# A change to a kernel

A Trainium2 kernel in Tile. Each change is traced through the code before it is run; then its result is given, and at the end why.

## The kernel

This version passes the check below. Parts that the changes do not touch are left out, as marked.

~~~python
from contextlib import ExitStack
import numpy as np
import concourse.bass as bass
import concourse.tile as tile
from concourse import mybir
from concourse.masks import make_identity
from concourse._compat import with_exitstack
F32 = mybir.dt.float32
F32R = mybir.dt.float32r
I32 = mybir.dt.int32
U32 = mybir.dt.uint32
AF = mybir.ActivationFunctionType
ALU = mybir.AluOpType
AX = mybir.AxisListType
PSUM = bass.MemoryType.PSUM
DRAM = bass.MemoryType.DRAM
P = 128
B, T, C = 4, 512, 512
NC = C // P
NT = T // P
# ... lines 21 to 26 left out
E, I = 8, 512
NI = I // P
CAP = B * T
BLK = 256
NBLK = 2 * B * T // BLK + E - 1
DUMP = E * CAP
ROWS_MOE = DUMP + BLK
W1W = NC * 2 * P
WEW = W1W + C
ALPHA = 1.702
HEADS, GROUPS, KVC = 16, 4, 128
HPG = HEADS // GROUPS
SCALE = KVC ** -0.5
MASKED = -1.0e30
INTER = 1408
NFF = INTER // P
RECIP_SCALE = -float(np.log(2.0)) / 2**23
RECIP_BIAS = float(np.log(2.0)) * (127.0 - 0.0430)
_COLS = [
# ... lines 46 to 51 left out
    ("b1", E * 2 * NI),
    ("gate_b", 1),
    ("gate_s", NFF),
    ("up_s", NFF),
# ... lines 56 to 71 left out
def block_kernel(ctx: ExitStack, tc: tile.TileContext, a: dict, out: bass.AP):
    nc = tc.nc
    const = ctx.enter_context(tc.tile_pool(name="const", bufs=1))
    dram = ctx.enter_context(tc.tile_pool(name="dram", bufs=1, space=DRAM))
    def banks(stack, name, **tags):
        assert sum(tags.values()) <= 8
        pool = stack.enter_context(
            tc.tile_pool(name=name, bufs=1, space=PSUM, reuse_waits="tile")
        )
        return lambda tag, name: pool.tile([P, 512], F32, tag=tag, name=name, bufs=tags[tag])
    def put_hi(eng, hi, src):
        if eng == "a":
            nc.scalar.copy(hi, src)
        elif eng == "v":
            nc.vector.tensor_copy(hi, src)
        else:
            nc.gpsimd.tensor_scalar(hi, src, 1.0, 1.0, ALU.mult, ALU.mult)
    def put_lo(eng, lo, src, hi):
        e = nc.vector if eng == "v" else nc.gpsimd
        e.tensor_tensor(lo, src, hi.bitcast(F32), ALU.subtract)
# ... lines 92 to 95 left out
    cols = const.tile([P, NCOLS], F32, name="cols")
    nc.sync.dma_start(out=cols, in_=a["cols"])
    rows = const.tile([P, NROWS], F32, name="rows")
    nc.scalar.dma_start(out=rows, in_=a["rows"].partition_broadcast(P))
    def col(name, i=0, n=1):
        lo = _COL[name][0] + i
        return cols[:, lo : lo + n]
# ... lines 103 to 105 left out
    ident = const.tile([P, P], F32, name="ident")
    make_identity(nc, ident)
    ones = const.tile([P, P], F32, name="ones")
    nc.gpsimd.memset(ones, 1.0)
    def triangle(name, op, step):
        t = const.tile([P, P], F32, name=name)
        nc.gpsimd.affine_select(out=t, in_=ones, compare_op=op, fill=0.0, base=0,
                                pattern=[[step, P]], channel_multiplier=-step)
        return t
# ... lines 115 to 137 stand in the diff
    decay = const.tile([P, 4 * NC, B], F32, name="decay")
    nc.vector.tensor_tensor(
        decay,
        ew.unsqueeze(2).to_broadcast([P, 4 * NC, B]),
        tf_dec.unsqueeze(1).to_broadcast([P, 4 * NC, B]),
        ALU.mult,
    )
    negA = const.tile([P, NH], F32, name="negA")
    nc.scalar.activation(negA, row("A_log"), AF.Exp)
    nc.vector.tensor_scalar(negA, negA, -1.0, None, ALU.mult)
    def scratch(name, shape):
        return dram.tile(shape, F32, name=name)
    x1d = [scratch(f"x1d_{b}", [P, NC, T]) for b in range(B)]
    gd = {(l, b): scratch(f"gd{l}_{b}", [P, NC, T]) for l in range(4) for b in range(B)}
    wxd = [scratch(f"wxd_{m}", [P, 2, NC, P]) for m in range(NCV)]
    wzd = [scratch(f"wzd_{j}", [P, 2, NC, ZW]) for j in range(NZ)]
    wod = [scratch(f"wod_{k}", [P, 2, C]) for k in range(NDI // 2)]
    b1d = scratch("b1d", [E, P, 2 * NI])
    hsd = scratch("hsd", [ROWS_MOE, C])
    ysd = scratch("ysd", [NBLK * BLK, C])
    late = {}
    for name, n in (("wk", GROUPS), ("wv", NC), ("wq", HEADS), ("wd", HEADS),
                    ("fg", NFF), ("fu", NFF), ("fd", NFF)):
        for i in range(n):
            late[name, i] = scratch(f"{name}d_{i}", [P, 2, 512])
    keep = ctx.enter_context(tc.tile_pool(name="moe_keep", bufs=1, reuse_waits="tile"))
    early = ctx.enter_context(ExitStack())
    wk = early.enter_context(tc.tile_pool(name="wkv", bufs=1, reuse_waits="tile"))
    class Row:
        pass
    def gate_unit(ls, b, cc):
        n = len(ls)
        kt = wk.tile([P, T], F32, tag="kt", name="kt", bufs=2)
        nc.sync.dma_start(out=kt, in_=a["fT"][cc * P : (cc + 1) * P, b, :])
        def weights(name, u):
            e = wk.tile([P, 2, T], F32, tag=name, name=name)
            if u is None:
# ... lines 175 to 177 left out
            nc.scalar.activation(e[:, 0, :], e[:, 1, :], AF.Exp)
# ... lines 179 to 181 left out
        f = wk.tile([P, 2, 2, T], F32, tag="wf", name="wf")
        r = wk.tile([P, 2, T], F32, tag="wr", name="wr")
        for i, l in enumerate(ls):
            lc = l * NC + cc
            d1 = decay[:, lc, b : b + 1]
            db = d1.to_broadcast([P, T])
# ... lines 188 to 191 left out
            nc.vector.scalar_tensor_tensor(
                f[:, :, i, : T - 1], r[:, :, 1:], d1, f[:, :, i, : T - 1], ALU.mult, ALU.add
            )
            eu = weights("eu", col("wkv_u", lc))
# ... lines 196 to 198 left out
        nc.scalar.activation(
            q, den.bitcast(I32), AF.Exp, scale=RECIP_SCALE, bias=c_log[:, b : b + 1]
        )
        nc.gpsimd.tensor_tensor(den, den, q, ALU.mult)
        nc.gpsimd.tensor_tensor(num, num, q, ALU.mult)
        nc.scalar.activation(q, den, AF.Square, scale=c_inv[:, b : b + 1], bias=1.0)
        nc.scalar.activation(q, q, AF.Square, bias=0.5)
        nc.vector.scalar_tensor_tensor(
            num, den, c_two[:, b : b + 1], num, ALU.subtract, ALU.mult
        )
        for i, l in enumerate(ls):
            g = wk.tile([P, T], F32, tag="g", name="g", bufs=2)
            nc.vector.scalar_tensor_tensor(g, r[:, i, :], 0.75, f[:, 1, i, :], ALU.add, ALU.mult)
            nc.sync.dma_start(out=gd[l, b][:, cc, :], in_=g)
    todo = [((0,), 0, cc) for cc in range(NC)]
    todo += [((0, 1), 1, cc) for cc in range(NC)]
    todo += [((1,), 0, cc) for cc in range(NC)]
    todo += [((0, 1), b, cc) for b in range(2, B) for cc in range(NC)]
    todo += [((2, 3), b, cc) for b in range(B) for cc in range(NC)]
    def pump(n=1):
        for _ in range(n):
            if todo:
                gate_unit(*todo.pop(0))
    def load_gate(pool, l, b, cc, bufs=2):
        g = pool.tile([P, T], F32, tag="gl", name="gl", bufs=bufs)
        nc.sync.dma_start(out=g, in_=gd[l, b][:, cc, :])
        return g
    def gated(th, x, g):
# ... lines 227 to 240 stand in the diff
        bank = banks(ph, "ps_ssm", inp=2, seg=2, tp=2, acc=2)
        pump(NC)
        b1s = wp.tile([P, E, 2, NI], F32, name="b1s")
        b1v = col("b1", 0, E * 2 * NI).rearrange("p (e g j) -> p e g j", e=E, g=2)
        nc.vector.tensor_scalar(b1s[:, :, 0, :], b1v[:, :, 0, :], ALPHA, None, ALU.mult)
        nc.vector.tensor_scalar(b1s[:, :, 1, :], b1v[:, :, 1, :], 1.0, None, ALU.add)
        nc.sync.dma_start(out=b1d.rearrange("e p f -> p e f"), in_=b1s.rearrange("p e g j -> p e (g j)"))
        zero = wp.tile([P, P], F32, name="zero")
        nc.gpsimd.memset(zero, 0.0)
        gw = wp.tile([P, NC, E], F32, name="gw")
        nc.sync.dma_start(out=gw, in_=a["gate_wT"])
        before = wp.tile([P, E, E], F32, name="before")
        nc.gpsimd.memset(before, 1.0)
# ... lines 254 to 260 stand in the diff
        wdt = wp.tile([P, 2, NC * NH], F32R, name="wdt")
        raw_split(wdt, a["wdt"], NC * NH, "a", "v")
        def conv_weights(b, m):
            w = wp.tile([P, 2, NC * P], F32R, tag="wx", name="wx", bufs=3)
            if b == 0:
                raw_split(w, a["wx"][m], NC * P, "a", "g")
                nc.sync.dma_start(out=wxd[m].rearrange("p a k c -> p a (k c)"), in_=w.bitcast(F32))
            else:
                nc.sync.dma_start(out=w.bitcast(F32), in_=wxd[m].rearrange("p a k c -> p a (k c)"))
            return w.rearrange("p a (k c) -> p a k c", c=P)
        def z_weights(b, j, t2):
            w = wp.tile([P, 2, NC * ZW], F32R, tag="wz", name="wz", bufs=2)
# ... lines 273 to 278 left out
        def out_weights(fresh, k2):
            w = wp.tile([P, 2, C], F32, tag="wo", name="wo", bufs=2)
            if fresh:
                nc.sync.dma_start(out=w, in_=a["wo"][:, k2 * 2 : k2 * 2 + 2, :])
                for k in range(2):
                    nc.scalar.activation(
                        w[:, k, :], w[:, k, :], AF.Copy, scale=col("norm_w", k2 * 2 + k)
# ... lines 286 to 290 left out
        def time_steps(h):
            w = wdt.rearrange("p a (k h) -> p a k h", h=NH)
            pt = bank("inp", "pt")
            for k in range(NC):
                mm3(pt[:NH, :], (w[:, 0, k, :], w[:, 1, k, :]), (h[:, 0, k, :], h[:, 1, k, :]),
                    k == 0, k == NC - 1)
            dtT = sm.tile([NH, T], F32, tag="rowsT", name="dtT")
            nc.scalar.copy(dtT, pt[:NH, :])
            pdt = bank("inp", "pdt")
            for t in range(NT):
                nc.tensor.transpose(
                    pdt[:, t * NH : (t + 1) * NH], dtT[:, t * P : (t + 1) * P], ident[:NH, :NH]
                )
            n = NT * NH
            def small(name):
                return sm.tile([P, n], F32, tag=name, name=name)
            v = small("dtv")
            nc.vector.tensor_tensor(
                v.rearrange("p (t h) -> p t h", h=NH),
                pdt[:, :n].rearrange("p (t h) -> p t h", h=NH),
                row("dt_bias").unsqueeze(1).to_broadcast([P, NT, NH]),
                ALU.add,
            )
            z = small("dtz")
            nc.vector.scalar_tensor_tensor(z, v, -1.0, v, ALU.mult, ALU.min)
            nc.scalar.activation(z, z, AF.Exp)
            w = small("dtw")
            nc.vector.tensor_scalar(w, z, 2.0, None, ALU.add)
            nc.vector.reciprocal(w, w)
            nc.vector.tensor_tensor(w, w, z, ALU.mult)
            w2 = small("dtw2")
            nc.vector.tensor_tensor(w2, w, w, ALU.mult)
            p = small("dtp")
# ... lines 324 to 333 left out
            nc.vector.tensor_tensor(
                dA, dt, negA.unsqueeze(1).to_broadcast([P, NT, NH]), ALU.mult
            )
            return dt, dA
        def conv_chunk(h, b, m):
            w = conv_weights(b, m)
            pc = bank("inp", "pc")
# ... lines 341 to 343 left out
            acc = sm.tile([P, T], F32, tag="cv", name="cv", bufs=2)
            nc.scalar.activation(
                acc, pc, AF.Identity, bias=col("conv_b", m), scale=col("conv_w", m * KC + KC - 1)
            )
            for s in range(1, KC):
                nc.vector.scalar_tensor_tensor(
                    acc[:, s:],
                    pc[:, : T - s],
                    col("conv_w", m * KC + KC - 1 - s),
# ... lines 353 to 357 left out
            res = sm.tile([P, T], F32, tag=tag, name=f"xc{m}", bufs=bufs)
            nc.scalar.activation(res, acc, AF.Silu)
            return res
        def z_gates(h, b, t2):
            zs = sm.tile([P, 2, DI], F32, tag="zs", name="zs", bufs=2)
            for j in range(NZ):
                w = z_weights(b, j, t2)
                pz = bank("inp", "pz").rearrange("p (t c) -> p t c", c=ZW)
                for i in range(2):
                    tok = slice((t2 * 2 + i) * P, (t2 * 2 + i + 1) * P)
                    for k in range(NC):
                        mm3(pz[:, i, :], (h[:, 0, k, tok], h[:, 1, k, tok]),
                            (w[:, 0, k, :], w[:, 1, k, :]), k == 0, k == NC - 1)
                nc.scalar.activation(zs[:, :, j * ZW : (j + 1) * ZW], pz, AF.Silu)
            return zs
        def heads(ap16, hh):
# ... lines 374 to 471 stand in the diff
            n = min(n, zfill)
            if n:
                zfill -= n
                nc.sync.dma_start(
                    out=hsd[zfill * P : (zfill + n) * P, :].rearrange("(p n) (k c) -> p (n k) c", p=P, c=P),
                    in_=zero.unsqueeze(1).to_broadcast([P, n * NC, P]),
                )
        def project(b):
            h = sm.tile([P, 2, NC, T], F32R, tag="h", name="h")
            for cc in range(NC):
                xg = sm.tile([P, T], F32, tag="xg", name="xg", bufs=2)
                nc.sync.dma_start(out=xg, in_=a["xT"][cc * P : (cc + 1) * P, b, :])
                hf = gated(xg, xg, load_gate(sm, 0, b, cc))
                put_hi("a", h[:, 0, cc, :], hf)
                put_lo("g", h[:, 1, cc, :], hf, h[:, 0, cc, :])
            v = Row()
            v.Bc = conv_chunk(h, b, NDI)
            v.Cc = conv_chunk(h, b, NDI + 1)
            v.dt, v.dA = time_steps(h)
# ... lines 491 to 496 left out
        def tile_in(v, t):
            tok = slice(t * P, (t + 1) * P)
            pe = bank("tp", "pe")
            for i, m in enumerate((tri_le, tri_gt, ones)):
# ... lines 501 to 504 left out
            nc.scalar.activation(v.ex.rearrange("p a h -> p (a h)"), pe[:, : 3 * NH], AF.Exp)
            pcb = bank("tp", "pcb")
            nc.tensor.matmul(pcb[:, :P], lhsT=v.Bc[:, tok], rhs=v.Cc[:, tok], start=True, stop=True)
            nc.tensor.transpose(pcb[:, P : 2 * P], v.Bc[:, tok], ident)
# ... lines 509 to 511 left out
            nc.scalar.copy(v.bt, pcb[:, P : 2 * P])
# ... lines 513 to 515 left out
            for hh in range(2):
                pxt = bank("tp", "pxt")
                for j in range(4):
                    nc.tensor.transpose(
                        pxt[:, j * P : (j + 1) * P], v.xc[hh * 4 + j][:, tok], ident
# ... lines 521 to 527 left out
                v.xdt.append(xdt)
                if t < NT - 1:
# ... lines 530 to 533 left out
                    v.xdd.append(xdd)
        def tile_half(v, t, hh):
            tok = slice(t * P, (t + 1) * P)
            first, last = t == 0, t == NT - 1
            ch = slice(hh * 512, (hh + 1) * 512)
            y, xdt = v.y[:, ch], v.xdt[hh]
            pyd = bank("acc", "pyd")
            for q in range(2):
                h0 = hh * 8 + q * 4
                r = sm.tile([P, 4, P], F32, tag="r", name="r", bufs=2)
                for i in range(4):
                    nc.scalar.activation(
                        r[:, i, :], tri_le, AF.Copy, scale=v.dA[:, t, h0 + i : h0 + i + 1]
# ... lines 547 to 556 left out
                for i in range(4):
                    hd = slice((q * 4 + i) * HD, (q * 4 + i + 1) * HD)
# ... lines 559 to 562 left out
            if not first:
                pyo = bank("acc", "pyo")
                nc.tensor.matmul(pyo, lhsT=v.Cc[:, tok], rhs=v.st[hh], start=True, stop=True)
# ... lines 566 to 568 left out
            if not last:
# ... lines 570 to 572 left out
                if first:
                    nc.scalar.copy(st, pst)
# ... lines 575 to 583 left out
        def tile_out(b, t, y, ss):
            tok = slice(t * P, (t + 1) * P)
# ... lines 586 to 592 left out
            for _ in range(3):
# ... lines 594 to 596 left out
            nc.scalar.activation(y, y, AF.Copy, scale=rs)
            yT = sm.tile([P, NDI, P], F32, tag="yT", name="yT")
            for hh in range(2):
                pyt = bank("tp", "pyt")
                for j in range(4):
                    c0 = (hh * 4 + j) * P
                    nc.tensor.transpose(pyt[:, j * P : (j + 1) * P], y[:, c0 : c0 + P], ident)
                nc.scalar.copy(
# ... lines 605 to 611 left out
                    nc.tensor.matmul(
                        po[:, m, :],
                        lhsT=wo[:, k % 2, m * P : (m + 1) * P],
                        rhs=yT[:, k, :],
                        start=(k == 0 and m == 0),
                        stop=(k == NDI - 1 and m == NC - 1),
                    )
            xs = sm.tile([P, NC, P], F32, tag="xs", name="xs")
# ... lines 620 to 625 stand in the diff
        next(parts)
        pump(2)
        done = None
        ahead = None
# ... lines 630 to 645 stand in the diff
                    ahead = next(parts)
            if b + 1 < B:
# ... lines 648 to 654 stand in the diff
        def small(name, shape):
            return sm.tile([P, *shape], F32, name=name)
        n_e = small("n_e", [E])
        nc.vector.tensor_tensor(n_e, base, first_row, ALU.subtract)
        steps = small("steps", [CAP // BLK])
        nc.gpsimd.iota(steps, pattern=[[BLK, CAP // BLK]], base=0, channel_multiplier=0,
                       allow_small_or_imprecise_dtypes=True)
        full = small("full", [E, CAP // BLK])
        nc.vector.tensor_tensor(
            full,
            n_e.unsqueeze(2).to_broadcast([P, E, CAP // BLK]),
            steps.unsqueeze(1).to_broadcast([P, E, CAP // BLK]),
            ALU.is_gt,
        )
        nb = small("nb", [E])
        nc.vector.tensor_reduce(nb, full, AX.X, ALU.add)
        upto = small("upto", [E, E])
        nc.gpsimd.memset(upto, 1.0)
        nc.gpsimd.affine_select(out=upto, in_=upto, compare_op=ALU.is_ge, fill=0.0, base=0,
                                pattern=[[1, E], [-1, E]], channel_multiplier=0)
        nc.vector.tensor_tensor(upto, upto, nb.unsqueeze(1).to_broadcast([P, E, E]), ALU.mult)
        cum = small("cum", [E])
        nc.vector.tensor_reduce(cum, upto, AX.X, ALU.add)
        ib = small("ib", [NBLK])
        nc.gpsimd.iota(ib, pattern=[[1, NBLK]], base=0, channel_multiplier=0,
                       allow_small_or_imprecise_dtypes=True)
        past = small("past", [NBLK, E])
        nc.vector.tensor_tensor(
            past,
            ib.unsqueeze(2).to_broadcast([P, NBLK, E]),
            cum.unsqueeze(1).to_broadcast([P, NBLK, E]),
            ALU.is_ge,
        )
        who = small("who", [2, NBLK])
        nc.vector.tensor_reduce(who[:, 0, :], past, AX.X, ALU.add)
        nc.vector.tensor_tensor(past, past, nb.unsqueeze(1).to_broadcast([P, NBLK, E]), ALU.mult)
        nc.vector.tensor_reduce(who[:, 1, :], past, AX.X, ALU.add)
        nc.vector.tensor_tensor(who[:, 1, :], ib, who[:, 1, :], ALU.subtract)
        nc.vector.tensor_scalar(who[:, 1, :], who[:, 1, :], float(BLK), None, ALU.mult)
        nc.vector.scalar_tensor_tensor(
            who[:, 1, :], who[:, 0, :], float(CAP), who[:, 1, :], ALU.mult, ALU.add
        )
        shift = small("shift", [E])
# ... lines 698 to 711 stand in the diff
        wp = ph.enter_context(tc.tile_pool(name="moe_w", bufs=1, reuse_waits="tile"))
        sm = ph.enter_context(tc.tile_pool(name="moe", bufs=2, reuse_waits="tile"))
        bank = banks(ph, "ps_moe", tp=2, gl=2, acc=4)
        prep = []
        prep += [(a[name][i], dst) for (name, i), dst in late.items()]
        def prepare(n):
            for _ in range(n):
                if prep:
                    src, dst = prep.pop(0)
                    raw = wp.tile([P, 512], F32, tag="praw", name="praw", bufs=2)
                    nc.sync.dma_start(out=raw, in_=src)
                    hl = wp.tile([P, 2, 512], F32R, tag="phl", name="phl", bufs=2)
                    put_hi("a", hl[:, 0, :], raw)
                    put_lo("g", hl[:, 1, :], raw, hl[:, 0, :])
                    nc.sync.dma_start(out=dst, in_=hl.bitcast(F32))
        for i in range(NBLK):
            e = nc.sync.value_load(tab[0:1, 0, i : i + 1], min_val=0, max_val=E - 1)
            r0 = nc.sync.value_load(tab[0:1, 1, i : i + 1], min_val=0, max_val=DUMP)
            hr = sm.tile([P, 2, C], F32, tag="hr", name="hr")
            nc.sync.dma_start(
                out=hr, in_=hsd[bass.ds(r0, BLK), :].rearrange("(n p) c -> p n c", p=P)
            )
            b1 = sm.tile([P, 2, NI], F32, tag="b1", name="b1")
            nc.sync.dma_start(
                out=b1.rearrange("p g j -> p (g j)"),
                in_=b1d[bass.ds(e, 1)].rearrange("o p f -> p (o f)"),
            )
            b2 = sm.tile([P, C], F32, tag="b2", name="b2")
            nc.sync.dma_start(out=b2, in_=a["b2"][bass.ds(e, 1), :].to_broadcast([P, C]))
            hT = sm.tile([P, 2, NC, BLK], F32R, tag="hT", name="hT")
            for k2 in range(NC // 2):
                pt = bank("tp", "pht")
                for k in range(2):
                    for n in range(2):
                        c0 = (k2 * 2 + k) * P
                        nc.tensor.transpose(
                            pt[:, (k * 2 + n) * P : (k * 2 + n + 1) * P], hr[:, n, c0 : c0 + P], ident
                        )
                ptv = pt.rearrange("p (k t) -> p k t", t=BLK)
                ks = slice(k2 * 2, k2 * 2 + 2)
                put_hi("a", hT[:, 0, ks, :], ptv)
                put_lo("v", hT[:, 1, ks, :], ptv, hT[:, 0, ks, :])
            po = [bank("acc", "po") for _ in range(2)]
            for j in range(NI):
                raw = wp.tile([P, WEW], F32, tag="wraw", name="wraw", bufs=4)
                nc.sync.dma_start(
                    out=raw, in_=a["we"][bass.ds(e, 1), j].rearrange("o p f -> p (o f)")
                )
                w = wp.tile([P, 2, WEW], F32R, tag="whl", name="whl", bufs=5)
                put_hi("a", w[:, 0, :], raw)
                put_lo("v", w[:, 1, :], raw, w[:, 0, :])
                w1 = w[:, :, :W1W].rearrange("p a (k g c) -> p a k g c", k=NC, g=2)
                w2 = w[:, :, W1W:]
                pg = bank("gl", "pg").rearrange("p (g t) -> p g t", t=BLK)
                for g in range(2):
                    for k in range(NC):
                        mm3(pg[:, g, :], (w1[:, 0, k, g, :], w1[:, 1, k, g, :]),
                            (hT[:, 0, k, :], hT[:, 1, k, :]), k == 0, k == NC - 1)
                sg = sm.tile([P, BLK], F32, tag="sg", name="sg")
                nc.scalar.activation(sg, pg[:, 0, :], AF.Silu, bias=b1[:, 0, j : j + 1], scale=ALPHA)
                nc.vector.scalar_tensor_tensor(
                    sg, pg[:, 1, :], b1[:, 1, j : j + 1], sg, ALU.add, ALU.mult
                )
                y = sm.tile([P, 2, BLK], F32R, tag="y", name="y", bufs=2)
                put_hi("g", y[:, 0, :], sg)
                put_lo("g", y[:, 1, :], sg, y[:, 0, :])
                for n in range(2):
                    ts = slice(n * P, (n + 1) * P)
                    mm3(po[n], (y[:, 0, ts], y[:, 1, ts]), (w2[:, 0, :], w2[:, 1, :]),
                        j == 0, j == NI - 1)
            ot = sm.tile([P, 2, C], F32, tag="ot", name="ot")
            for n in range(2):
                nc.vector.scalar_tensor_tensor(
                    ot[:, n, :], po[n], 1.0 / ALPHA, b2, ALU.mult, ALU.add
                )
            nc.sync.dma_start(
                out=ysd[i * BLK : (i + 1) * BLK, :].rearrange("(n p) c -> p n c", p=P), in_=ot
            )
            pump(1)
            prepare(4)
        pump(len(todo))
        prepare(len(prep))
    early.close()
    with ExitStack() as ph:
        wa = ph.enter_context(tc.tile_pool(name="att_w", bufs=2, reuse_waits="tile"))
        sm = ph.enter_context(tc.tile_pool(name="att", bufs=2, reuse_waits="tile"))
        mask = wa.tile([P, P], F32, name="mask", bufs=1)
        nc.gpsimd.memset(mask, 0.0)
        nc.gpsimd.affine_select(out=mask, in_=mask, compare_op=ALU.is_ge, fill=MASKED, base=0,
                                pattern=[[-1, P]], channel_multiplier=1)
        def weights(name, i):
            tag, bufs = ("wd", HPG + 1) if name == "wd" else ("w4", 6)
            w = wa.tile([P, 2, 512], F32R, tag=tag, name=name, bufs=bufs)
            nc.sync.dma_start(out=w.bitcast(F32), in_=late[name, i])
            return w
        def combine(b, bank):
            x = sm.tile([P, NC, T], F32, tag="x", name="x")
            nc.sync.dma_start(out=x, in_=x1d[b])
# ... lines 810 to 826 stand in the diff
                    nc.tensor.transpose(
                        pt[:, c * P : (c + 1) * P], ys[0][:, c * P : (c + 1) * P], ident
                    )
                xv = x[:, :, t * P : (t + 1) * P]
                nc.vector.tensor_tensor(xv, xv, pt.rearrange("p (c t) -> p c t", t=P), ALU.add)
            return x
        def gate(l, b, x):
            h = sm.tile([P, 2, NC, T], F32R, tag="h", name="h")
            for cc in range(NC):
                th = sm.tile([P, T], F32, tag="th", name="th")
                hf = gated(th, x[:, cc, :], load_gate(sm, l, b, cc))
                put_hi("a", h[:, 0, cc, :], hf)
                put_lo("v", h[:, 1, cc, :], hf, h[:, 0, cc, :])
            return h
        def keys_values(h, bank):
            kT = sm.tile([P, GROUPS, 2, T], F32R, tag="kT", name="kT", bufs=1)
            for g in range(GROUPS):
                w = weights("wk", g).rearrange("p a (k c) -> p a k c", c=KVC)
# ... lines 845 to 848 left out
                put_hi("a", kT[:, g, 0, :], pk)
                put_lo("v", kT[:, g, 1, :], pk, kT[:, g, 0, :])
            v = sm.tile([P, NT, 2, GROUPS * KVC], F32R, tag="v", name="v", bufs=1)
            w = [weights("wv", k) for k in range(NC)]
            for t in range(NT):
                tok = slice(t * P, (t + 1) * P)
                pv = bank("q", "pv")
                for k in range(NC):
                    mm3(pv, (h[:, 0, k, tok], h[:, 1, k, tok]), (w[k][:, 0, :], w[k][:, 1, :]),
                        k == 0, k == NC - 1)
                put_hi("a", v[:, t, 0, :], pv)
                put_lo("v", v[:, t, 1, :], pv, v[:, t, 0, :])
            return kT, v
        def attend(x, h, kT, v, bank, between):
            for g in range(GROUPS):
                ctxT, wds = [], []
                for i in range(HPG):
                    wq = weights("wq", g * HPG + i).rearrange("p a (k c) -> p a k c", c=KVC)
                    wds.append(weights("wd", g * HPG + i))
                    pq = bank("q", "pq")
                    for k in range(NC):
                        mm3(pq, (wq[:, 0, k, :], wq[:, 1, k, :]), (h[:, 0, k, :], h[:, 1, k, :]),
                            k == 0, k == NC - 1)
                    q = sm.tile([P, 2, T], F32R, tag="q", name="q")
                    nc.scalar.mul(q[:, 0, :], pq, SCALE)
                    nc.vector.scalar_tensor_tensor(
                        q[:, 1, :], pq, SCALE, q[:, 0, :].bitcast(F32), ALU.mult, ALU.subtract
                    )
                    pT = sm.tile([P, 2, NT * (NT + 1) // 2, P], F32R, tag="pT", name="pT")
                    for qi in range(NT):
                        n = (qi + 1) * P
                        qs = slice(qi * P, n)
# ... lines 881 to 885 left out
                        nc.vector.tensor_reduce(nmax, psc[:, :n], AX.X, ALU.max, negate=True)
                        pr = sm.tile([P, T], F32, tag="pr", name="pr", bufs=3)
                        rsum = sm.tile([P, 1], F32, tag="rsum", name="rsum", bufs=4)
                        nc.scalar.activation(
                            pr[:, :n], psc[:, :n], AF.Exp, bias=nmax, accum_out=rsum
# ... lines 891 to 898 left out
                        for j0, n, at, step in ((0, 2, qi, 3), (2, 2, qi + 5, 1)):
                            n = min(n, qi + 1 - j0)
                            if n > 0:
                                pv = ptp[:, j0 * P : (j0 + n) * P].rearrange("p (j q) -> p j q", q=P)
# ... lines 903 to 935 left out
                hf = sm.tile([P, T], F32, tag="th", name="hf")
# ... lines 937 to 946 left out
                ot = sm.tile([P, T], F32, tag="th", name="ot")
# ... lines 948 to 969 left out
def _lay_out(n):
# ... lines 971 to 977 left out
    w1, b1 = np.asarray(n["L0_ffn_w1"]), np.asarray(n["L0_ffn_b1"])
    w2 = np.asarray(n["L0_ffn_w2"])
    inp = np.asarray(n["L0_attn_in_proj_w"])
# ... lines 981 to 1003 left out
    wq = np.asarray(n["L1_attn_w_q"]).reshape(NC, P, HEADS, KVC).transpose(2, 1, 0, 3)
    wkv_ = np.asarray(n["L1_attn_w_kv"]).reshape(NC, P, 2, GROUPS, KVC)
    wd = np.asarray(n["L1_attn_w_dense"]).reshape(HEADS, P, C)
# ... lines 1007 to 1042 left out
~~~

## The check

Each version is built for the chip and then run in the instruction-level simulator with its race detector on. The run must end, and the outputs must be finite and agree with the reference within bounds. A version can fail by a data race, a semaphore race, a deadlock, NaN or inf, wrong values, a read of memory that it has not written, or a refusal by the build. The simulator fills memory that was never written with NaN and refuses most reads of bytes that still belong to an earlier tile. Tile gives a tile its slot at its first write; tiles of one tag take their slots in the order in which the code first writes them, while other ready work may be reordered; a deadlock over slots is found when the kernel is built.

## Change 1, to the kernel above

~~~diff
--- before.py
+++ after.py
@@ -115,23 +115,28 @@
     tri_le = triangle("tri_le", ALU.is_ge, 1)
     tri_lt = triangle("tri_lt", ALU.is_gt, 1)
     tri_gt = triangle("tri_gt", ALU.is_gt, -1)
-    tf = const.tile([P, B], F32, name="tf")
+    th = const.tile([P, B], F32, name="tf")
     with ExitStack() as ph:
         tf_ps = banks(ph, "ps_tf", tf=1)("tf", "tf_ps")
         nc.tensor.matmul(tf_ps[:, :B], lhsT=ones, rhs=col("condT", 0, B), start=True, stop=True)
-        nc.scalar.activation(tf, tf_ps[:, :B], AF.Sigmoid)
+        nc.scalar.activation(th, tf_ps[:, :B], AF.Tanh, scale=0.5)
     tf_dec = const.tile([P, B], F32, name="tf_dec")
-    nc.vector.tensor_scalar(tf_dec, tf, 0.5, 0.5, ALU.mult, ALU.add)
+    nc.vector.tensor_scalar(tf_dec, th, 0.25, 0.75, ALU.mult, ALU.add)
+    v = const.tile([P, B], F32, name="c_sq")
+    nc.vector.tensor_scalar(v, th, 0.05, 0.45, ALU.mult, ALU.add)
     c_log = const.tile([P, B], F32, name="c_log")
+    nc.vector.tensor_scalar(c_log, v, 1.115, RECIP_BIAS - 0.9026, ALU.mult, ALU.add)
+    c_inv = const.tile([P, B], F32, name="c_inv")
     c_two = const.tile([P, B], F32, name="c_two")
-    c_inv = const.tile([P, B], F32, name="c_inv")
-    nc.vector.tensor_scalar(c_two, tf, 0.1, 0.4, ALU.mult, ALU.add)
-    nc.scalar.activation(c_log, c_two, AF.Ln)
-    nc.vector.tensor_scalar(c_log, c_log, 0.5, RECIP_BIAS, ALU.mult, ALU.add)
-    nc.scalar.activation(c_two, c_two, AF.Sqrt)
-    nc.vector.reciprocal(c_inv, c_two)
+    c = const.tile([P, B], F32, name="c_one")
+    nc.vector.tensor_scalar(c, v, 0.746, 0.3355, ALU.mult, ALU.add)
+    for _ in range(3):
+        nc.vector.reciprocal(c_inv, c)
+        nc.vector.tensor_tensor(c_inv, c_inv, v, ALU.mult)
+        nc.vector.tensor_tensor(c_two, c, c_inv, ALU.add)
+        nc.vector.tensor_scalar(c, c_two, 0.5, None, ALU.mult)
+    nc.vector.reciprocal(c_inv, c)
     nc.vector.tensor_scalar(c_inv, c_inv, -1.0, None, ALU.mult)
-    nc.vector.tensor_scalar(c_two, c_two, 2.0, None, ALU.mult)
     ew = const.tile([P, 4 * NC], F32, name="ew")
     nc.scalar.activation(ew, col("wkv_w", 0, 4 * NC), AF.Exp)
     nc.scalar.activation(ew, ew, AF.Exp, scale=-1.0)
@@ -227,14 +232,14 @@
         nc.scalar.activation(th, x, AF.Tanh, scale=-0.5)
         nc.vector.scalar_tensor_tensor(th, th, 1.0, g, ALU.subtract, ALU.mult)
         return th
-    gates12 = []
-    picks = keep.tile([P, B, 2, NT, E], F32, name="picks")
-    rows_of = keep.tile([P, B, 2, NT], F32, name="rows_of")
-    slots = keep.tile([P, B, 2 * NT], U32, name="slots")
-    base = keep.tile([P, E], F32, name="base0")
-    nc.gpsimd.iota(base, pattern=[[CAP, E]], base=0, channel_multiplier=0,
+    picks = keep.tile([P, B, NT, 2, E], F32, name="picks")
+    w12 = keep.tile([P, B, NT, 2], F32, name="w12")
+    rows_of = keep.tile([P, B, NT, 2], F32, name="rows_of")
+    slots = keep.tile([P, B, NT, 2], U32, name="slots")
+    first_row = keep.tile([P, E], F32, name="first_row")
+    nc.gpsimd.iota(first_row, pattern=[[CAP, E]], base=0, channel_multiplier=0,
                    allow_small_or_imprecise_dtypes=True)
-    first_row = base
+    base = first_row
     with ExitStack() as ph:
         wp = ph.enter_context(tc.tile_pool(name="ssm_w", bufs=1, reuse_waits="tile"))
         sm = ph.enter_context(tc.tile_pool(name="ssm", bufs=1, reuse_waits="tile"))
@@ -254,7 +259,7 @@
         nc.gpsimd.affine_select(out=before, in_=before, compare_op=ALU.is_gt, fill=0.0, base=0,
                                 pattern=[[1, E], [-1, E]], channel_multiplier=0)
         def raw_split(hl, src, n, eng_hi, eng_lo):
-            raw = sm.tile([P, n], F32, tag="hr", name="raw", bufs=2)
+            raw = sm.tile([P, n], F32, tag="raw", name="raw", bufs=1)
             nc.sync.dma_start(out=raw, in_=src)
             put_hi(eng_hi, hl[:, 0, :], raw)
             put_lo(eng_lo, hl[:, 1, :], raw, hl[:, 0, :])
@@ -374,98 +379,77 @@
             return ap16[:, hh * 8 : (hh + 1) * 8].unsqueeze(2).to_broadcast([P, 8, HD])
         def split(ap512):
             return ap512.rearrange("p (h d) -> p h d", d=HD)
-        def route(b, base):
-            hr = [sm.tile([P, 2, C], F32, tag="hr", name="hr", bufs=2) for _ in range(NT // 2)]
+        def route(b, t, xs):
+            nonlocal base
+            tok = slice(t * P, (t + 1) * P)
+            gl = sm.tile([P, NC, P], F32, tag="gt1", name="gt1")
+            nc.sync.dma_start(out=gl, in_=gd[1, b][:, :, tok])
+            h1 = sm.tile([P, NC, P], F32, tag="h1", name="h1")
+            gated(h1, xs, gl)
             pl = bank("inp", "pl")
             for cc in range(NC):
-                xg = sm.tile([P, T], F32, tag="xg", name="xg", bufs=2)
-                nc.sync.dma_start(out=xg, in_=x1d[b][:, cc, :])
-                h1 = gated(xg, xg, load_gate(sm, 1, b, cc))
                 nc.tensor.matmul(
-                    pl[:E, :], lhsT=gw[:, cc, :], rhs=h1, start=(cc == 0), stop=(cc == NC - 1)
-                )
-                pt = bank("inp", "pht")
-                for t in range(NT):
-                    nc.tensor.transpose(
-                        pt[:, t * P : (t + 1) * P], h1[:, t * P : (t + 1) * P], ident
-                    )
-                for i in range(NT // 2):
-                    nc.scalar.copy(
-                        hr[i][:, :, cc * P : (cc + 1) * P],
-                        pt[:, i * 2 * P : (i + 1) * 2 * P].rearrange("p (t c) -> p t c", c=P),
-                    )
+                    pl[:E, :P], lhsT=gw[:, cc, :], rhs=h1[:, cc, :], start=(cc == 0), stop=(cc == NC - 1)
+                )
+            lgT = sm.tile([E, P], F32, tag="lgT", name="lgT")
+            nc.scalar.activation(lgT, pl[:E, :P], AF.Identity, bias=col("gate_b")[:E])
+            pt = bank("inp", "pht")
+            for cc in range(NC):
+                nc.tensor.transpose(pt[:, cc * P : (cc + 1) * P], h1[:, cc, :], ident)
+            hr = sm.tile([P, C], F32, tag="hr", name="hr")
+            nc.scalar.copy(hr, pt)
             def small(name, shape, dt=F32):
                 return sm.tile([P, *shape], dt, tag=name, name=name)
-            lgT = sm.tile([E, T], F32, tag="rowsT", name="lgT")
-            nc.scalar.activation(lgT, pl[:E, :], AF.Identity, bias=col("gate_b")[:E])
             pr = bank("inp", "prt")
-            for t in range(NT):
-                nc.tensor.transpose(
-                    pr[:, t * E : (t + 1) * E], lgT[:, t * P : (t + 1) * P], ident[:E, :E]
-                )
-            lg = small("lg", [NT, E])
-            nc.vector.tensor_copy(lg.rearrange("p t e -> p (t e)"), pr[:, : NT * E])
-            l_e = lg.unsqueeze(3).to_broadcast([P, NT, E, E])
-            l_j = lg.unsqueeze(2).to_broadcast([P, NT, E, E])
-            gt = small("gt", [NT, E, E])
+            nc.tensor.transpose(pr[:, :E], lgT, ident[:E, :E])
+            lg = small("lg", [E])
+            nc.vector.tensor_copy(lg, pr[:, :E])
+            l_e = lg.unsqueeze(2).to_broadcast([P, E, E])
+            l_j = lg.unsqueeze(1).to_broadcast([P, E, E])
+            gt = small("gt", [E, E])
             nc.vector.tensor_tensor(gt, l_j, l_e, ALU.is_gt)
-            eq = small("eq", [NT, E, E])
+            eq = small("eq", [E, E])
             nc.vector.tensor_tensor(eq, l_j, l_e, ALU.is_equal)
-            nc.vector.tensor_tensor(
-                eq, eq, before.unsqueeze(1).to_broadcast([P, NT, E, E]), ALU.mult
-            )
+            nc.vector.tensor_tensor(eq, eq, before, ALU.mult)
             nc.vector.tensor_tensor(gt, gt, eq, ALU.add)
-            rank = small("rank", [NT, E])
+            rank = small("rank", [E])
             nc.vector.tensor_reduce(rank, gt, AX.X, ALU.add)
-            is1, is2 = picks[:, b, 0], picks[:, b, 1]
+            is1, is2 = picks[:, b, t, 0, :], picks[:, b, t, 1, :]
             nc.vector.tensor_scalar(is1, rank, 0.0, None, ALU.is_equal)
             nc.vector.tensor_scalar(is2, rank, 1.0, None, ALU.is_equal)
-            sel = small("sel", [NT, E])
+            sel = small("sel", [E])
             nc.vector.tensor_tensor(sel, is1, is2, ALU.add)
             pp = bank("inp", "pp")
-            n = NT * E
-            sf = sel.rearrange("p t e -> p (t e)")
-            nc.tensor.matmul(pp[:, :n], lhsT=tri_lt, rhs=sf, start=True, stop=True)
-            nc.tensor.matmul(pp[:, n : 2 * n], lhsT=ones, rhs=sf, start=True, stop=True)
-            upto = small("upto", [NT + 1, E])
-            nc.vector.tensor_copy(upto[:, 0, :], base)
-            for t in range(NT):
-                nc.vector.tensor_tensor(
-                    upto[:, t + 1, :], upto[:, t, :], pp[:, n + t * E : n + (t + 1) * E], ALU.add
-                )
-            pos = small("pos", [NT, E])
+            nc.tensor.matmul(pp[:, :E], lhsT=tri_lt, rhs=sel, start=True, stop=True)
+            nc.tensor.matmul(pp[:, E : 2 * E], lhsT=ones, rhs=sel, start=True, stop=True)
+            pos = small("pos", [E])
+            nc.vector.tensor_tensor(pos, pp[:, :E], base, ALU.add)
+            after = keep.tile([P, E], F32, tag="base", name="base", bufs=2)
+            nc.vector.tensor_tensor(after, base, pp[:, E : 2 * E], ALU.add)
+            base = after
+            w = small("slw", [2, E])
             nc.vector.tensor_tensor(
-                pos, pp[:, :n].rearrange("p (t e) -> p t e", e=E), upto[:, :NT, :], ALU.add
+                w, picks[:, b, t], pos.unsqueeze(1).to_broadcast([P, 2, E]), ALU.mult
             )
-            after = keep.tile([P, E], F32, name=f"base{b + 1}")
-            nc.vector.tensor_copy(after, upto[:, NT, :])
-            sl = rows_of[:, b]
-            for i, m in enumerate((is1, is2)):
-                w = small("slw", [NT, E])
-                nc.vector.tensor_tensor(w, m, pos, ALU.mult)
-                nc.vector.tensor_reduce(sl[:, i, :], w, AX.X, ALU.add)
-            slot = sm.tile([P, 2 * NT], U32, tag="slot", name="slot", bufs=2)
-            nc.vector.tensor_copy(slot, sl.rearrange("p i t -> p (i t)"))
-            for t in range(NT):
-                for i in range(2):
-                    n = i * NT + t
-                    nc.gpsimd.indirect_dma_start(
-                        out=hsd, in_=hr[t // 2][:, t % 2, :], in_offset=None,
-                        out_offset=bass.IndirectOffsetOnAxis(ap=slot[:, n : n + 1], axis=0),
-                    )
-            v1 = small("v1", [NT])
-            nc.vector.tensor_reduce(v1, lg, AX.X, ALU.max)
+            sl = rows_of[:, b, t, :]
+            nc.vector.tensor_reduce(sl, w, AX.X, ALU.add)
+            slot = sm.tile([P, 2], U32, tag="slot", name="slot", bufs=2)
+            nc.vector.tensor_copy(slot, sl)
+            for i in range(2):
+                nc.gpsimd.indirect_dma_start(
+                    out=hsd, in_=hr, in_offset=None,
+                    out_offset=bass.IndirectOffsetOnAxis(ap=slot[:, i : i + 1], axis=0),
+                )
+            v = small("v", [2])
+            nc.vector.tensor_reduce(v[:, 0:1], lg, AX.X, ALU.max)
             nc.vector.tensor_tensor(lg, lg, is2, ALU.mult)
-            v2 = small("v2", [NT])
-            nc.vector.tensor_reduce(v2, lg, AX.X, ALU.add)
-            nc.vector.tensor_tensor(v2, v2, v1, ALU.subtract)
-            nc.scalar.activation(v2, v2, AF.Exp)
-            nc.vector.tensor_scalar(v1, v2, 1.0, None, ALU.add)
-            w12 = keep.tile([P, 2, NT], F32, name=f"w12_{b}")
-            nc.vector.reciprocal(w12[:, 0, :], v1)
-            nc.vector.tensor_tensor(w12[:, 1, :], v2, w12[:, 0, :], ALU.mult)
-            gates12.append(w12)
-            return after
+            nc.vector.tensor_reduce(v[:, 1:2], lg, AX.X, ALU.add)
+            nc.vector.tensor_tensor(v[:, 1:2], v[:, 1:2], v[:, 0:1], ALU.subtract)
+            nc.scalar.activation(v[:, 1:2], v[:, 1:2], AF.Exp)
+            nc.vector.tensor_scalar(v[:, 0:1], v[:, 1:2], 1.0, None, ALU.add)
+            w1 = w12[:, b, t, 0:1]
+            nc.vector.reciprocal(w1, v[:, 0:1])
+            nc.vector.tensor_tensor(w12[:, b, t, 1:2], v[:, 1:2], w1, ALU.mult)
         zfill = ROWS_MOE // P
         def fill(n):
             nonlocal zfill
@@ -620,6 +604,7 @@
             nc.sync.dma_start(out=xs, in_=a["xT"][:, b, tok].rearrange("(c p) t -> p c t", p=P))
             nc.vector.tensor_tensor(xs, xs, po, ALU.add)
             nc.sync.dma_start(out=x1d[b][:, :, tok], in_=xs)
+            route(b, t, xs)
         parts = project(0)
         v = next(parts)
         pump(2)
@@ -630,16 +615,14 @@
         for b in range(B):
             v.st = [None, None]
             for t in range(NT):
-                if b == 0:
-                    fill(33)
+                if b == 0 and t == 0:
+                    fill(ROWS_MOE // P)
                 tile_in(v, t)
                 tile_half(v, t, 0)
                 tile_half(v, t, 1)
                 if done:
                     tile_out(*done)
                 done = (b, t, v.y, v.ss)
-                if t == 1 and b > 0:
-                    base = route(b - 1, base)
                 pump(2 if b == 0 else 1)
                 if t == 2 and b + 1 < B:
                     parts = project(b + 1)
@@ -648,7 +631,6 @@
                 next(parts)
                 v = ahead
         tile_out(*done)
-        base = route(B - 1, base)
     tab = keep.tile([P, 2, NBLK], I32, name="tab")
     with ExitStack() as ph:
         sm = ph.enter_context(tc.tile_pool(name="tab", bufs=1, reuse_waits="tile"))
@@ -698,14 +680,14 @@
         nc.vector.tensor_tensor(shift, cum, nb, ALU.subtract)
         nc.vector.tensor_scalar(shift, shift, float(BLK), None, ALU.mult)
         nc.vector.tensor_tensor(shift, shift, first_row, ALU.subtract)
-        pv = picks.rearrange("p b i t e -> p (b i t) e")
-        rv = rows_of.rearrange("p b i t -> p (b i t)")
+        pv = picks.rearrange("p b t i e -> p (b t i) e")
+        rv = rows_of.rearrange("p b t i -> p (b t i)")
         nc.vector.tensor_tensor(
             pv, pv, shift.unsqueeze(1).to_broadcast([P, B * 2 * NT, E]), ALU.mult
         )
         add = small("add", [B * 2 * NT])
         nc.vector.tensor_reduce(add, pv, AX.X, ALU.add)
-        nc.vector.tensor_tensor(slots.rearrange("p b n -> p (b n)"), rv, add, ALU.add)
+        nc.vector.tensor_tensor(slots.rearrange("p b t i -> p (b t i)"), rv, add, ALU.add)
         nc.vector.tensor_scalar(tab[:, 1, :], who[:, 1, :], float(DUMP), None, ALU.min)
         nc.vector.tensor_scalar(tab[:, 0, :], who[:, 0, :], float(E - 1), None, ALU.min)
     with ExitStack() as ph:
@@ -810,17 +792,16 @@
             for t in range(NT):
                 ys = []
                 for i in range(2):
-                    n = i * NT + t
                     y = sm.tile([P, C], F32, tag=f"yg{i}", name=f"yg{i}")
                     nc.gpsimd.indirect_dma_start(
                         out=y, out_offset=None, in_=ysd,
-                        in_offset=bass.IndirectOffsetOnAxis(ap=slots[:, b, n : n + 1], axis=0),
+                        in_offset=bass.IndirectOffsetOnAxis(ap=slots[:, b, t, i : i + 1], axis=0),
                     )
                     ys.append(y)
-                w = gates12[b]
-                nc.scalar.activation(ys[0], ys[0], AF.Copy, scale=w[:, 0, t : t + 1])
+                w = w12[:, b, t, :]
+                nc.scalar.activation(ys[0], ys[0], AF.Copy, scale=w[:, 0:1])
                 nc.vector.scalar_tensor_tensor(
-                    ys[0], ys[1], w[:, 1, t : t + 1], ys[0], ALU.mult, ALU.add
+                    ys[0], ys[1], w[:, 1:2], ys[0], ALU.mult, ALU.add
                 )
                 pt = bank("tp", "pyt")
                 for c in range(NC):
~~~

### Trace

1. The diff, hunk by hunk.
 - Constants: `th` (Tanh) replaces `tf` (Sigmoid). `tf_dec` is rebuilt from `th`, and `c_log`, `c_inv` and `c_two` are rebuilt through `v` and `c`, with three loop trips.
 - Keep tiles: `picks`, `rows_of` and `slots` are reordered to [b, t, i]. `w12` becomes one tile, `first_row` is renamed, and tag `base` has bufs=2.
 - `raw_split`: tag `hr` with 2 buffers becomes tag `raw` with 1.
 - `route(b, t, xs)`: runs per 128 tokens. It reads `gd[1, b][:, :, tok]` and uses tags `gt1`, `h1`, `hr`, `lgT`, and bank tag `inp`.
 - `tile_out` calls `route`. The fill becomes one call at b=0, t=0. The two old `route` calls are removed.
 - Table and `combine`: the index order follows the new layout.

2. Constants. Sigmoid(x) = 0.5 + 0.5·tanh(x/2), so 0.5·tf + 0.5 = 0.25·th + 0.75, and 0.1·tf + 0.4 = 0.05·th + 0.45. Both new lines match. `v` therefore lies in 0.4 to 0.5. Is the linear `c_log` close enough? At 0.4, 1.115v − 0.9026 = −0.4566 against 0.5·ln 0.4 = −0.4581. At 0.45 it is −0.4009 against −0.3993. At 0.5 it is −0.3451 against −0.3466. The error is about 0.0016 on the seed of a reciprocal that already carries about 3 percent. With den·q = c(1+e), the printed chain gives (1−e)(1+e) and a factor in e² and e⁴ completed by the `0.75` add, leaving about e⁶. That is near 1e-9.

3. Square root. The seed at v=0.4 is 0.6339 against 0.63246. Each trip takes c_inv = v/c, c_two = c + v/c, c = c_two/2. One trip already squares a 0.2 percent error, and three reach fp32 rounding. After the last trip `c_two` is exactly 2c, and `c_inv` becomes −1/c. Every operand is written before it is read. `th` holds [P, B] from `tf_ps[:, :B]`. This hunk keeps the values.

4. Base chain. `base = first_row` is the first input. Each `route` reads `base` for `pos` and `after`, then rebinds it under `nonlocal base`. Can two slots stall? The third `after` takes the first one's slot, whose readers are `pos` and `after` of call two, both earlier. The last call (b=3, t=3) leaves the total, read by `n_e`. The chain closes without a cycle.

5. Fill. ROWS_MOE = 8·2048 + 256 = 16640 rows, or 130 groups of P. `fill(ROWS_MOE // P)` at b=0, t=0 emits one DMA with in_ [128, 520, 128], which matches `p (n k) c` with n=130, k=4. Is the descriptor count too high? 128·520/16 = 4160 runs per engine, plus one, against the 65,535 per engine that the Trainium skill's page on DMA gives. The fill is emitted before any scatter into `hsd`, so the tracked overlap on that tensor orders zero first, rows second.

6. Space in `ssm`. Old `hr` took 2·4096 = 8192 bytes. New `raw` is at most NC·ZW·4 (ZW is not printed), `hr`, `gt1` and `h1` are 2048 each, and `lgT` is 512. The small tiles shrink by about 2.3 KiB. Growth is small and the total cannot be formed.

7. `route` shapes. `gated(h1, xs, gl)` works on [P, 4, 128] throughout. `pl[:E, :P]` receives four accumulating matmuls with start at cc=0. `pt` is filled by four transposes into 512 columns. `pp` holds two complete groups in disjoint columns [0,8) and [8,16), each a single matmul, so the clearing of written-bits loses no partial sum. `pl` is read by `lgT` before `pr` needs an `inp` slot. `w` [P, 2, E] multiplies `picks[:, b, t]` by broadcast `pos`, and the reduce gives two rows. GpSimd touches only SBUF and DRAM here. `slots[:, b, t, i : i + 1]` and `w12[:, b, t, :]` agree with the writer's order.

8. Who writes `gd[1, b]` before the moved read? `gate_unit` writes it through `nc.sync.dma_start(out=gd[l, b][:, cc, :], in_=g)`, and `todo` fixes the order:
 - units 0-3: l=0, b=0
 - units 4-7: l=0 and 1, b=1
 - units 8-11: l=1, b=0, cc=0..3
 - units 12-19: l=0 and 1, b=2 and 3

9. Pump count by hand. `pump(NC)` gives 4. After `v = next(parts)`, `pump(2)` gives 6. After the second `next(parts)`, `pump(2)` gives 8. Trip b=0, t=0: `done` is None, so no `tile_out`; then `pump(2)` gives 10. Trip b=0, t=1: `tile_out(*done)` runs with (0, 0, ...) before this trip's pump, and its last line is `route(b, t, xs)`.

10. At that point units 0 to 9 have been issued. Of `gd[1, 0]`, only cc=0 (unit 8) and cc=1 (unit 9) are written. `nc.sync.dma_start(out=gl, in_=gd[1, b][:, :, tok])` reads all four cc. Units 10 and 11, for cc=2 and cc=3, are issued by the `pump(2)` at the end of trip t=1, after the read. Can Tile repair this? Dependencies follow program order: a read ahead of a write becomes write-after-read, which holds the write behind the read. The read cannot be moved behind its producer.

11. Does another pump intervene? Lines 491 to 496 in `project` and parts of `tile_in` and `tile_half` are left out. No printed line there pumps, and the explicit pumps around the two `next(parts)` calls do the pacing. In the old code `route(0, ...)` ran at b=1, t=1, after 8 + 4·2 = 16 units by the end of b=0 and 17 after b=1, t=0. All of units 8-11 were then done. The removed call placement carried that guarantee.

12. Later trips. `route(0, 1)` at t=2 sees 12 units and is covered. b=1 needs units 4-7, issued early. `route(2, 0)` runs at b=2, t=1: 16 units, plus 4 in b=1, plus 1, makes 21, covering 12-19. Only the first call is short, by two chunks.

13. Consequence. The unwritten halves of `gl`, chunks 2 and 3, come from DRAM scratch that nothing wrote. They enter `h1`, the logits, the ranks and the scatter rows. This happens on every schedule, since it is set by issue order. The other hunks close. The forecast is a read of never-written memory at the first `route`, with NaN further on as the same fault's later face. The reservation is a possible pump in the lines left out.

Verdict before the run: it reads memory that it has not written, or goes out of bounds (chance of passing: 13 in 100).

### Result

The version produced NaN or inf.

~~~text
NonfiniteError: gd1_0_125 has 32768 nan elements, 50%
~~~

## Trying a fix

Step 10 found it. The message's `gd1_0_125` is scratch `gd1_0`, tile `gd[1, 0]`. Its 32768 NaN elements, 50%, are chunks 2 and 3 of the [P, NC, P] read: 2·128·128 of 65536. The repair must issue those chunks' units before `route(0, 0, xs)`.

~~~diff
--- before.py
+++ after.py
@@ -217,6 +217,6 @@
             nc.sync.dma_start(out=gd[l, b][:, cc, :], in_=g)
     todo = [((0,), 0, cc) for cc in range(NC)]
+    todo += [((1,), 0, cc) for cc in range(NC)]
     todo += [((0, 1), 1, cc) for cc in range(NC)]
-    todo += [((1,), 0, cc) for cc in range(NC)]
     todo += [((0, 1), b, cc) for b in range(2, B) for cc in range(NC)]
     todo += [((2, 3), b, cc) for b in range(B) for cc in range(NC)]
~~~

Swapped, units 4 to 7 fill `gd[1, 0]`, and ten units precede the first `route`. Units 8 to 11 now fill batch 1; `project(1)` starts likely after the pump at t=2, with 14 issued. Later units keep their places, and no tile or byte is added. What remains is a second fault in the routing, the scatter after the single fill, or a value bound, none of which the failed run reached. Chance of passing: 85 in 100.

The patched version passed the check.

The run confirms the patched program in the simulator; it was not run on a chip. Swapping two batches of `todo` cures the fault: every chunk of `gd[1, 0]` is written before `route` reads it. It gives up slack: `gd[0, 1]` is now units 8 to 11, where it was 4 to 7, with 14 issued before `project(1)` is created. By step 12's counts no other `route` call needs mending. The run tested the other hunks together, so no one of them is proven alone.

## Why change 1 failed

The rule rests on how Tile tracks accesses: a tracked dependency follows program order, so every producer of a scratch chunk must be issued before its reader. Before the change the late call of `route` protected these lines, with 17 units issued. A chip would be harmed too, since half of `gl` would be whatever the DRAM scratch held. NaN itself is the simulator's fill.

The trace in hindsight. Steps 8 to 10 decided it. The forecast of an unwritten read names the same access that the message reports as NaN.

Step 13 is false in "NaN further on": the message places the NaN in the scratch itself, at that read.

Step 6 is false in "shrink by about 2.3 KiB": the printed small tiles go from 2944 to 728 bytes, 2216 bytes or about 2.2 KiB.

Steps 2 and 11 rested on left-out lines. The exact share settles step 11's doubt, since a further pump before the read would have changed it. The failing version had already been built, which bears out the space of step 6 and the slots of step 4. It stopped too early to settle the values in steps 2 to 7; the patched version ran to the end with those hunks in place, so together they keep the outputs within the bounds. No second fault showed.

To carry over. When a consumer is moved earlier in a kernel whose producers are issued from a paced work list, count the units issued before each of its calls. Compare that count with the list position of every chunk that the call reads.
